# A change to a kernel

A Trainium2 kernel in Tile. Each change is traced through the code before it is run; then its result is given, and at the end why.

## The inputs

The reference program's inputs, by name, type and shape:

~~~text
x: float32 [8, 128, 64, 64]
L0_conv_off_w: float32 [27, 128, 3, 3]
L0_conv_off_b: float32 [27]
L0_conv_w: float32 [128, 128, 3, 3]
L0_conv_b: float32 [128]
L0_conv_gamma: float32 [128]
L0_conv_beta: float32 [128]
L1_conv_gate_w: float32 [4, 128]
L1_conv_gate_b: float32 [4]
L1_conv_gate_bias: float32 [4]
L1_conv_expert_w: float32 [4, 128, 128, 3, 3]
L1_conv_expert_b: float32 [4, 128]
L1_conv_shared_w: float32 [128, 128, 3, 3]
L1_conv_shared_b: float32 [128]
~~~

## The kernel

This version passes the check below. Parts that the changes do not touch are left out, as marked.

~~~python
from contextlib import ExitStack
import concourse.bass as bass
import concourse.tile as tile
from concourse import mybir
from concourse._compat import with_exitstack
from concourse.masks import make_identity
F32 = mybir.dt.float32
I32 = mybir.dt.int32
AF = mybir.ActivationFunctionType
ALU = mybir.AluOpType
AX = mybir.AxisListType
PSUM = bass.MemoryType.PSUM
DRAM = bass.MemoryType.DRAM
P = 128
H = W = 64
HW = H * W
HP = WP = H + 2
TAPS = 9
NT = HW // P
CH = 512
NCH = HW // CH
TPC = CH // P
TH = NT // 2
NQ = HP * WP // P
TQ = 4
MARGIN = WP + 1
NE = 4
TOPK = 2
GN_EPS = 1e-5
BN_EPS = 1e-5
REACH = 2
NR = 2 * REACH + 1
T = 4
Q = T + 2 * REACH
HALF = Q * Q
NCOL = 15
NROW = H // T
NB = NROW // 2
GT = 3
NGR = NCOL // GT
M = 3 * T
WB = W + 2
ROWPAD = REACH
NQI = H + 2 * ROWPAD
XSTEP = TAPS * T
YSTEP = TAPS * W
GROW = NR * YSTEP
EARLY = 2
BLOCK = "block"
OFF_AT = 16
XROW = (NCOL + 1) * T * XSTEP
JROW = Q * XROW
PLANE = 3 * WB
ROW = 3 * PLANE
# ... lines 55 to 73 left out
):
    nc = tc.nc
    B = x.shape[0]
    const = ctx.enter_context(tc.tile_pool(name="const", bufs=1))
    small = ctx.enter_context(tc.tile_pool(name="small", bufs=2))
    dram = ctx.enter_context(tc.tile_pool(name="dram", bufs=1, space=DRAM))
    gsel = const.tile([P, 32, 4], F32, name="gsel")
# ... lines 81 to 90 left out
    nhalf = const.tile([P, 1], F32, name="nhalf")
    nc.gpsimd.memset(nhalf, -0.5)
    db_sb = const.tile([P, 1], F32, name="db_sb")
    gamma_sb = const.tile([P, 1], F32, name="gamma_sb")
    beta_sb = const.tile([P, 1], F32, name="beta_sb")
    ydram = [dram.tile([P, HW], F32, name=f"yd{b}") for b in range(B)]
    ymv = const.tile([P, 2], F32, name="ymv")
    def rsqrt(dst, var, eps):
        ve = small.tile([P, 1], F32, name="ve")
        nc.vector.tensor_scalar(ve, var, eps, None, ALU.add)
        nc.gpsimd.tensor_tensor(dst, ve, nhalf, ALU.pow)
    def group_affine(ps_s, stats, scale=None, shift=None):
        mv = small.tile([P, 2], F32, name="mv")
        nc.vector.bn_aggr(mv, stats)
        pm = ps_s.tile([P, 4], F32, name="pm", tag="pss")
        nc.tensor.matmul(pm[:, 0:1], lhsT=gsel, rhs=mv[:, 0:1], start=True, stop=True)
        d = small.tile([P, 1], F32, name="d")
        nc.vector.tensor_tensor(d, mv[:, 0:1], pm[:, 0:1], ALU.subtract)
        e = small.tile([P, 1], F32, name="e")
        nc.vector.scalar_tensor_tensor(e, d, d, mv[:, 1:2], ALU.mult, ALU.add)
        pv = ps_s.tile([P, 4], F32, name="pv", tag="pss")
        nc.tensor.matmul(pv[:, 0:1], lhsT=gsel, rhs=e, start=True, stop=True)
        gm = small.tile([P, 1], F32, name="gm")
        nc.vector.tensor_tensor(gm, mv[:, 0:1], d, ALU.subtract)
        if scale is None:
            scale = small.tile([P, 1], F32, name="scale")
            shift = small.tile([P, 1], F32, name="shift")
        rsqrt(scale, pv[:, 0:1], GN_EPS)
        nc.vector.scalar_tensor_tensor(shift, gm, -1.0, scale, ALU.mult, ALU.mult)
        pooled = small.tile([P, 1], F32, name="pooled")
        nc.vector.tensor_tensor(pooled, d, scale, ALU.mult)
        return scale, shift, pooled
    def clear_border(t):
        nc.gpsimd.memset(t[:, 0, :], 0.0)
        nc.gpsimd.memset(t[:, HP - 1, :], 0.0)
        nc.gpsimd.memset(t[:, 1 : HP - 1, 0:1], 0.0)
        nc.gpsimd.memset(t[:, 1 : HP - 1, WP - 1 : WP], 0.0)
    def padded(pool, name):
        t = pool.tile([P, HP, WP], F32, name=name)
        clear_border(t)
        return t
    rowwise = [dram.tile([H, 27, W], F32, name=f"rowwise{b}") for b in range(B)]
    colwise = [dram.tile([TAPS, W, H], F32, name=f"colwise{b}") for b in range(B)]
    tables_y, tables_x = (
        [dram.tile([n], F32, name=f"tab{a}{i}") for i in range(2)]
# ... lines 136 to 138 left out
    steps = const.tile([P, NR], F32, name="steps")
    for r in range(NR):
        nc.gpsimd.memset(steps[:, r : r + 1], float(REACH - r))
    ones_r = const.tile([P, 1], F32, name="ones_r")
# ... lines 143 to 145 left out
    most = const.tile([P, B], F32, name="most")
    pads = [const.tile([P, NQI, W], F32, name=f"pad{i}") for i in range(2)]
    count_i = const.tile([1, 1], I32, name="count_i")
    def dense():
        with ExitStack() as st:
            st.enter_context(tc.manual_schedule())
            a1 = st.enter_context(tc.tile_pool(name="d1", bufs=1))
            a2 = st.enter_context(tc.tile_pool(name="d2", bufs=2))
            a3 = st.enter_context(tc.tile_pool(name="d3", bufs=2))
            a6 = st.enter_context(tc.tile_pool(name="d6", bufs=4))
            ps_c = st.enter_context(tc.tile_pool(name="ps_c", bufs=1, space=PSUM))
            ps_q = st.enter_context(tc.tile_pool(name="ps_q", bufs=3, space=PSUM))
            ps_y = st.enter_context(tc.tile_pool(name="ps_y", bufs=1, space=PSUM))
            picked = [a1.tile([P, NCOL, 2, Q, Q], F32, name=f"picked{i}") for i in range(2)]
# ... lines 160 to 162 left out
            offw_sb = a1.tile([P, TAPS, 32], F32, name="offw_sb")
            nc.gpsimd.memset(offw_sb[:, :, 27:32], 0.0)
            offu_sb = [a1.tile([P, 3, 32], F32, name=f"offu_sb{i}") for i in range(2)]
            offb_sb = a1.tile([P, 1], F32, name="offb_sb")
            nc.gpsimd.memset(offb_sb, 0.0)
            ident = a1.tile([P, P], F32, name="ident")
# ... lines 169 to 173 left out
            nudge = a1.tile([P, 2], F32, name="nudge")
# ... lines 175 to 183 left out
            combos = [a1.tile([P, H // 2, W], F32, name=f"combo{i}") for i in range(2)]
# ... lines 185 to 193 left out
            x_wts = [a1.tile([P, XROW], F32, name=f"xwts{i}") for i in range(3)]
            y_wts = [a1.tile([P, T, 3, W, 3], F32, name=f"ywts{i}") for i in range(2)]
            for t in y_wts:
                nc.gpsimd.memset(t, 0.0)
            samples = [a1.tile([P, 31, 3, WB], F32, name=f"samples{i}") for i in range(2)]
            dw_sb = a1.tile([P, TAPS, P], F32, name="dw_sb")
            ystats = a1.tile([P, B, NB + 1, 6], F32, name="ystats")
            ymvs = a1.tile([P, B, 2], F32, name="ymvs")
            count_f = a1.tile([1, 1], F32, name="count_f")
            nc.scalar.activation(count_f, nhalf[0:1], AF.Sigmoid)
            xts, ss, late = {}, {}, []
            bands = [(b, j) for b in range(B) for j in range(NB)]
            def pause(n):
                for _ in range(n):
                    yield
            def load_image(b):
                if b >= B:
                    return
                for q in range(4):
                    rows = slice(16 * q, 16 * q + 16)
                    nc.sync.dma_start(
                        out=pads[b % 2][:, ROWPAD + 16 * q : ROWPAD + 16 * q + 16],
                        in_=x[b].rearrange("c (h w) -> c h w", w=W)[:, rows],
                    )
                    yield from pause(4)
            def tables(b):
                if b == B:
                    return
                pad = pads[b % 2]
                yield from pause(12)
                stats = small.tile([P, NCH, 6], F32, name="stats")
                part = [
# ... lines 226 to 228 left out
                for c in range(NCH):
                    nc.vector.bn_stats(stats[:, c, :], part[c])
                    yield from pause(2)
                mv = small.tile([P, 2], F32, name="mv")
                nc.vector.bn_aggr(mv, stats)
                yield BLOCK
                pm = ps_c.tile([P, CH], F32, name="pm", tag="pc")
                nc.tensor.matmul(pm[:, 0:1], lhsT=gsel, rhs=mv[:, 0:1], start=True, stop=True)
                yield from pause(2)
                d = small.tile([P, 1], F32, name="d")
                nc.vector.tensor_tensor(d, mv[:, 0:1], pm[:, 0:1], ALU.subtract)
                ev = small.tile([P, 1], F32, name="e")
                nc.vector.scalar_tensor_tensor(ev, d, d, mv[:, 1:2], ALU.mult, ALU.add)
                gm = small.tile([P, 1], F32, name="gm")
                nc.vector.tensor_tensor(gm, mv[:, 0:1], d, ALU.subtract)
                yield BLOCK
                pv = ps_c.tile([P, CH], F32, name="pv", tag="pc")
                nc.tensor.matmul(pv[:, 0:1], lhsT=gsel, rhs=ev, start=True, stop=True)
                yield from pause(2)
                ve = small.tile([P, 1], F32, name="ve")
                nc.vector.tensor_scalar(ve, pv[:, 0:1], GN_EPS, None, ALU.add)
                yield from pause(3)
                scale = small.tile([P, 1], F32, name="scale")
                nc.gpsimd.tensor_tensor(scale, ve, nhalf, ALU.pow)
                yield from pause(8)
                shift = small.tile([P, 1], F32, name="shift")
                nc.vector.scalar_tensor_tensor(shift, gm, -1.0, scale, ALU.mult, ALU.mult)
                yield
                for c in range(0, NCH, 2):
# ... lines 258 to 260 left out
                    )
                    yield from pause(2)
                yield from pause(2)
                om = a1.tile([P, 2, HW // 4], F32, name="om", tag="om")
                omr = om[:, 0]
# ... lines 266 to 268 left out
                def combine(j):
# ... lines 270 to 273 left out
                    for half in range(2):
# ... lines 275 to 281 left out
                        )
                        yield from pause(2)
                combo_of = {1: combos[0], 2: combos[1], 0: combos[0], 3: combos[1]}
                weight_of = {
# ... lines 286 to 288 left out
                def tap(j, kx):
                    if kx == 1:
                        pcs[j] = ps_c.tile([P, CH], F32, name="pc", tag="pc")
                    lo, hi = max(0, 1 - kx), min(W, W + 1 - kx)
                    for q in range(4):
                        nc.tensor.matmul(
# ... lines 295 to 299 left out
                            start=(kx == 1), stop=(kx == 2),
                            skip_group_check=True,
                        )
                def taken(j):
                    return pcs.pop(j).rearrange("p (t w) -> p t w", w=W)
                def block(j):
                    yield BLOCK
                    for kx in (1, 0, 2):
                        tap(j, kx)
                    yield from pause(2)
                for j in (1, 2):
                    yield from combine(j)
# ... lines 312 to 323 left out
                yield
                by_rows = omr.rearrange("p (h w) -> p h w", w=W)
                turned = omc.rearrange("p w h -> p h w")
                if b:
                    nc.scalar.copy(turned, by_rows)
                else:
                    nc.scalar.copy(turned[:, 0 : H // 8], by_rows[:, 0 : H // 8])
                    nc.vector.tensor_copy(turned[:, H // 8 :], by_rows[:, H // 8 :])
                yield from pause(4)
                for j in range(4):
                    (nc.sync if b or j % 2 == 0 else nc.scalar).dma_start(
                        out=rowwise[b][H // 4 * j : H // 4 * (j + 1)].rearrange("h s w -> s h w"),
                        in_=omr[32 * j : 32 * j + 27].rearrange("p (h w) -> p h w", w=W),
                    )
                    (nc.gpsimd if b or j % 2 == 0 else nc.sync).dma_start(
                        out=colwise[b][:, :, H // 4 * j : H // 4 * (j + 1)],
                        in_=omc[32 * j + 9 : 32 * j + 18],
                    )
                nc.vector.tensor_reduce(
                    most[:, b : b + 1], omr, AX.X, ALU.max, apply_absolute_value=True
                )
                if b == 0:
                    for g in range(2):
                        pick(g)
                yield from pause(14)
                by_row = rowwise[b].rearrange("h (t k u) w -> h t k (u w)", t=3, k=3)
                for k in range(3):
                    lo, hi = max(0, k - 1), min(H, H + k - 1)
                    places = [(slice(lo, hi), slice(lo + 1 - k, hi + 1 - k), k)]
                    if k == 2:
                        places.append((slice(0, 1), slice(0, 1), 0))
                    if k == 0:
                        places.append((slice(H - 1, H), slice(H - 1, H), 2))
                    for outs, parts, v in places:
                        nc.sync.dma_start(out=raw_off[parts, v], in_=by_row[outs, 0::2, k])
                        parts = slice(W + parts.start, W + parts.stop)
                        (nc.gpsimd if b or k == 1 else nc.scalar).dma_start(
                            out=raw_off[parts, v, 0].rearrange("p (u h) -> p u h", u=3),
                            in_=colwise[b][k::3].rearrange("s w h -> w s h")[outs],
                        )
                if b == 0:
                    for _ in pixels(0):
                        pass
                yield from pause(30)
                def moved(side, t, *dims):
                    one = raw_off[sides[side], 0, t, 0:1]
                    step = {"v": [6 * W, 3], "j": [1, W], "u": [W + 1, 3]}
                    return bass.AP(
                        tensor=one.tensor, offset=one.offset - 1,
                        ap=[list(one.ap[0])] + [step[d] for d in dims],
                    )
                by_y, by_mask = (
                    t.rearrange("p (v j u) -> p v j u", v=3, u=3) for t in (dist[sides[0]], mask)
                )
                by_x = dist[sides[1]].rearrange("p (j u v) -> p j u v", v=3, u=3)
                for i in range(2):
                    nc.vector.tensor_scalar(
                        raw_off[:, 2 * i, 0], raw_off[:, 2 * i, 0], nudge[:, i : i + 1],
                        None, ALU.add,
                    )
                nc.vector.tensor_copy(by_y, moved(0, 0, "v", "j", "u"))
                nc.vector.tensor_copy(by_y[:, :, 0, 0], raw_off[sides[0], :, 0, 2 * W])
                nc.vector.tensor_copy(by_y[:, :, W - 1, 2], raw_off[sides[0], :, 0, W - 1])
                yield from pause(2)
                nc.vector.tensor_copy(by_x, moved(1, 0, "j", "u", "v"))
                nc.vector.tensor_copy(by_x[:, 0, 0], raw_off[sides[1], :, 0, 2 * W])
                nc.vector.tensor_copy(by_x[:, W - 1, 2], raw_off[sides[1], :, 0, W - 1])
                yield from pause(2)
                def tent(one, d, i, parts):
                    nc.scalar.activation(one, d, AF.Abs, bias=steps[parts, i : i + 1])
                    yield
                    nc.scalar.activation(one, one, AF.Relu, bias=1.0, scale=-1.0)
# ... lines 396 to 408 left out
                ):
                    nc.scalar.activation(out_, in_, AF.Sigmoid)
                yield from pause(2)
                work = a1.tile([P, NR, YSTEP], F32, name="work", tag="om")
                def store_y(i, n):
                    nc.sync.dma_start(
                        out=bass.AP(
                            tensor=y_table[b].tensor,
                            offset=y_table[b].offset + i * GROW + (NR - 1 - i) * YSTEP,
                            ap=[[GROW, H], [GROW - YSTEP, n], [1, YSTEP]],
                        ),
                        in_=work[sides[0], i : i + n],
                    )
                def edges(i):
                    for first, slot, left in ((0, NCOL * T, 0), (W - 2, NCOL * T + 2, W - Q)):
                        for c in range(2):
                            q = first + c + i - REACH - left
                            if 0 <= q < Q:
                                yield first + c, q, slot + c
                def to_table(engine, first, step, part):
                    engine.dma_start(
                        out=bass.AP(
                            tensor=x_table[b].tensor,
                            offset=x_table[b].offset + first,
                            ap=[[step, part.shape[0]], [JROW, part.shape[1]], [1, XSTEP]],
                        ),
                        in_=part,
                    )
                def store_x(i, j0, engines):
                    by_rows = work[W:P, i, j0 * XSTEP :].rearrange("p (j k) -> p j k", k=XSTEP)
                    parts = [
                        (slice(2 + c, W - 2, T), c + i, c, T * XSTEP) for c in range(T)
                    ]
                    pairs = {}
                    for w, q, slot in edges(i):
                        pairs.setdefault(w // T, []).append((w, q, slot))
                    for at in pairs.values():
                        w, q, slot = at[0]
                        parts.append((slice(w, w + len(at)), q, slot, XROW + XSTEP))
                    for k, (rows, q, slot, step) in enumerate(parts):
                        to_table(
                            engines[k % len(engines)],
                            j0 * JROW + q * XROW + slot * XSTEP, step, by_rows[rows],
                        )
                def store_early(j0, engines):
                    def block(rows, tents, j):
                        return early_x[rows, tents, j * XSTEP : (j + 1) * XSTEP]
                    k = 0
                    for j in range(j0, j0 + 2):
                        at = x_table[b].offset + j * JROW
                        for c in range(T):
                            engines[k % len(engines)].dma_start(
                                out=bass.AP(
                                    tensor=x_table[b].tensor,
                                    offset=at + c * XROW + c * XSTEP,
                                    ap=[[T * XSTEP, NCOL], [XROW, NR], [1, XSTEP]],
                                ),
                                in_=block(slice(2 + c, W - 2, T), slice(0, NR), j),
                            )
                            k += 1
                        for w in (0, 1, W - 2, W - 1):
                            mine = [
                                (i, q, slot) for i in range(NR) for v, q, slot in edges(i)
                                if v == w
                            ]
                            i, q, slot = mine[0]
                            engines[k % len(engines)].dma_start(
                                out=bass.AP(
                                    tensor=x_table[b].tensor,
                                    offset=at + q * XROW + slot * XSTEP,
                                    ap=[[0, 1], [XROW, len(mine)], [1, XSTEP]],
                                ),
                                in_=block(slice(w, w + 1), slice(i, i + len(mine)), j),
                            )
                            k += 1
                def masked(i):
                    nc.vector.tensor_tensor(work[0:W, i], work[0:W, i], mask, ALU.mult)
                if b:
                    for i in range(NR):
                        yield from tent(work[:, i], dist, i, slice(0, P))
                        yield from pause(5)
                        masked(i)
                        store_x(i, 0, (nc.sync,))
                        yield from pause(4)
                    store_y(0, NR)
                    return
                store_early(0, (nc.gpsimd, nc.gpsimd, nc.sync))
                load_x(0, nc.gpsimd, ((0, 8 * T), (NCOL * T, 4), (8 * T, 7 * T)))
                for i in range(NR):
                    for _ in tent(work[:, i], dist, i, slice(0, P)):
                        pass
                    masked(i)
                    store_y(i, 1)
                for k in range(2 * T):
                    load_y(0, k, nc.scalar if k % 2 else nc.sync)
                store_early(2, (nc.gpsimd,))
                load_x(1, nc.gpsimd)
                for k in range(2 * T):
                    load_y(1, k, nc.gpsimd)
                for i in range(NR):
                    store_x(i, 2 * EARLY, (nc.sync,))
            def load_y(g, k, engine):
                if g >= len(bands):
                    return
                b, j = bands[g]
                h, r = divmod(k, T)
                at = HALF * h + r * Q
                engine.dma_start(
                    out=y_wts[g % 2][at : at + NR * Q, r].rearrange("p a b c -> p (a b c)"),
                    in_=bass.AP(
                        tensor=y_table[b].tensor,
                        offset=y_table[b].offset + (2 * T * j + k) * GROW + (NR - 1) * YSTEP,
                        ap=[[GROW - YSTEP, NR], [0, Q], [1, YSTEP]],
                    ),
                )
# ... lines 524 to 539 left out
            def pick(g):
                b, j = bands[g]
                for h in range(2):
                    one = pads[b % 2][:, 2 * T * j + T * h : 2 * T * j + T * h + 1, 0:1]
                    nc.vector.tensor_copy(
                        picked[g % 2][:, :, h],
                        bass.AP(
                            tensor=one.tensor, offset=one.offset,
                            ap=[list(one.ap[0]), [T, NCOL], [W, Q], [1, Q]],
                        ),
                    )
            def pixels(g):
                xts[g] = a2.tile([P, NCOL, P], F32, name="xt")
                for c0 in range(0, NCOL, 4):
                    n = min(4, NCOL - c0)
                    pt = ps_c.tile([P, 4, P], F32, name="pt", tag="pc")
                    for c in range(n):
                        nc.tensor.transpose(
                            pt[:, c],
                            picked[g % 2][:, c0 + c].rearrange("p h y x -> p (h y x)"),
                            ident,
                        )
                    nc.scalar.copy(xts[g][:, c0 : c0 + n], pt[:, 0:n])
                    yield
            def width(q):
                return GT * T + 2 * (q in (0, NGR - 1))
            def weights(n):
                if n >= len(bands) * NGR:
                    return
                g, q = divmod(n, NGR)
                s = a6.tile([P, M, 3 * (GT * T + 2)], F32, name="s")
                by_x = x_wts[g % 3].rearrange("p (c m x) -> p m c x", m=M, x=3)
                by_y = y_wts[g % 2].rearrange("p r y w x -> p (r y) w x")
                main = GT * T * q
                parts = [(2 * (q == 0), main, 2 + main, GT * T)]
                if q == 0:
                    parts.append((0, NCOL * T, 0, 2))
                if q == NGR - 1:
                    parts.append((GT * T, NCOL * T + 2, W - 2, 2))
                for at, c, w, k in parts:
                    nc.vector.tensor_tensor(
                        s[:, :, 3 * at : 3 * (at + k)].rearrange("p m (c x) -> p m c x", x=3),
                        by_x[:, :, c : c + k], by_y[:, :, w : w + k], ALU.mult,
                    )
                ss[n] = s
            def sample(n):
                g, q = divmod(n, NGR)
                s, wide = ss.pop(n), 3 * width(q)
                pq = ps_q.tile([P, 2, CH], F32, name="pq")
                by_m = pq[:, :, 0 : M * wide].rearrange("p h (m k) -> p h m k", m=M)
                at = 0
                for c in range(GT * q, GT * q + GT):
                    k = 3 * (T + 2 * (c in (0, NCOL - 1)))
                    for h in range(2):
                        rows = slice(HALF * h, HALF * h + HALF)
                        nc.tensor.matmul(
                            by_m[:, h, :, at : at + k],
                            lhsT=xts[g][rows, c],
                            rhs=s[rows, :, at : at + k],
                            start=True, stop=True,
                        )
                    at += k
                t = samples[g % 2]
                one = t[:, 6:7, 0, 0:1]
                first = 0 if q == 0 else 2 + GT * T * q
                nc.scalar.copy(
                    bass.AP(
                        tensor=one.tensor, offset=one.offset + first,
                        ap=[
                            list(one.ap[0]), [M * PLANE, 2], [PLANE, M], [WB + 1, 3],
                            [1, width(q)],
                        ],
                    ),
                    by_m.rearrange("p h m (a x) -> p h m x a", x=3),
                )
                by_h = t[:, 6:30].rearrange("p (h m) x w -> p h m x w", h=2)
                if q == 0:
                    nc.vector.tensor_copy(by_h[:, :, :, 2, 1], by_m[..., 0])
                if q == NGR - 1:
                    nc.vector.tensor_copy(by_h[:, :, :, 0, W], by_m[..., wide - 1])
            def close(g):
                j = bands[g][1]
                t = samples[g % 2]
                inner = slice(1, W + 1)
                if j == 0:
                    nc.vector.tensor_copy(t[:, 5, :, inner], t[:, 6, :, inner])
                if j == NB - 1:
                    nc.vector.tensor_copy(t[:, 30, :, inner], t[:, 29, :, inner])
                else:
                    nc.vector.tensor_copy(
                        samples[(g + 1) % 2][:, 2:6, :, inner], t[:, 26:30, :, inner]
                    )
            def conv(g):
                b, j = bands[g]
                o = 2 * T * j - 1
                spans = (
                    [(0, 7)] if j == 0 else [(o, 8)] if j < NB - 1 else [(o, 5), (o + 5, 4)]
                )
                for e, (o, n) in enumerate(spans):
                    py = ps_y.tile([P, CH], F32, name="py")[:, 0 : n * W]
                    for i in range(TAPS):
                        yy, xx = divmod(i, 3)
                        m = 3 * (o + 1 - yy - 2 * T * j + 2) + yy
                        nc.tensor.matmul(
                            py,
                            lhsT=dw_sb[:, 3 * (2 - yy) + 2 - xx],
                            rhs=samples[g % 2][:, m : m + 3 * n - 2 : 3, xx, 1 : W + 1],
                            start=(i == 0), stop=(i == TAPS - 1),
                        )
                        yield
                    y = a3.tile([P, CH], F32, name="y")[:, 0 : n * W]
                    nc.scalar.activation(y, py, AF.Identity, bias=db_sb)
                    late.append((nc.vector.bn_stats, ystats[:, b, j + e, :], y))
                    nc.sync.dma_start(out=ydram[b][:, o * W : (o + n) * W], in_=y)
            STATS = 30
            made, later = tables(0), tables(1)
            for _ in load_image(0):
                pass
            raw = combos[0].rearrange("p h w -> p (h w)")
            raw_w = raw[:, 0 : TAPS * 27].rearrange("p (k s t) -> p k s t", s=3, t=TAPS)
            raw_b = raw[0:1, TAPS * 27 : TAPS * 27 + 27].rearrange("p (s t) -> p s t", t=TAPS)
            nc.sync.dma_start(out=raw_w.rearrange("p k s t -> p k (s t)"), in_=off_w)
            nc.sync.dma_start(out=raw_b.rearrange("p s t -> p (s t)"), in_=off_b)
            reversed_w = offw_sb[:, :, 0:27].rearrange("p k (s t) -> p k s t", t=TAPS)
            offb_row = raw[0:1, TAPS * 30 : TAPS * 33]
            reversed_b = offb_row.rearrange("p (s t) -> p s t", t=TAPS)
            for k in range(TAPS):
                nc.scalar.copy(reversed_w[:, :, :, k], raw_w[:, :, :, TAPS - 1 - k])
            for k in range(TAPS):
                nc.scalar.copy(reversed_b[:, :, k], raw_b[:, :, TAPS - 1 - k])
            for j in range(4):
                nc.sync.dma_start(out=offb_sb[32 * j : 32 * j + 27], in_=offb_row)
            for t in tables_x:
                nc.sync.dma_start(
                    out=t.rearrange("(p n) -> p n", p=P),
                    in_=y_wts[1].rearrange("p r y w x -> p (r y w x)"),
                )
            def reach():
                near = a1.tile([P, B], F32, name="near")
                nc.vector.tensor_scalar(near, most, float(REACH), None, ALU.is_lt)
                pn = ps_c.tile([P, CH], F32, name="pn", tag="pc")[:, 0:B]
                nc.tensor.matmul(pn[0:1], lhsT=ones_r, rhs=near, start=True, stop=True)
                nc.vector.tensor_reduce(count_f, pn[0:1], AX.X, ALU.add)
                nc.vector.tensor_copy(count_i, count_f)
            u1, u2 = offu_sb
            nc.gpsimd.tensor_tensor(u2, offw_sb[:, 0:3], offw_sb[:, 6:9], ALU.add)
            nc.gpsimd.tensor_tensor(u1, u2, offw_sb[:, 3:6], ALU.add)
            nc.gpsimd.tensor_tensor(u2, u2, offw_sb[:, 3:6], ALU.subtract)
            for u in offu_sb:
                nc.scalar.activation(u, u, AF.Copy, scale=0.5)
            nc.sync.dma_start(out=dw_sb, in_=dw)
            for t, src in ((db_sb, db), (gamma_sb, gamma), (beta_sb, beta)):
                nc.sync.dma_start(out=t, in_=src)
            for _ in load_image(1):
                pass
            for _ in made:
                pass
            for _ in range(STATS):
                next(later)
            AHEAD = 3
            for n in range(AHEAD):
                weights(n)
            made = later
            loads, asked = iter(()), False
            PIXELS, BLOCKS = (0, 1, 5, 6), (3, 8)
            def put_off():
                for f, *args in late:
                    f(*args)
                late.clear()
            def tick():
                nonlocal asked
                next(loads, None)
                if not asked:
                    asked = next(made, None) == BLOCK
            for g in range(len(bands) + 1):
                b, j = bands[g] if g < len(bands) else (B, 0)
                if j == NB - 2:
                    for _ in made:
                        pass
                    asked = False
                    made = tables(b + 2) if b + 2 < B else iter(())
                turned = pixels(g + 1) if g + 1 < len(bands) else iter(())
                for q in range(NGR):
                    if g < len(bands):
                        weights(g * NGR + q + AHEAD)
                        sample(g * NGR + q)
                        if q == 0:
                            load_x(g + 2, nc.gpsimd)
                        if q in (2, 3):
                            for k in range(T * (q - 2), T * (q - 1)):
                                load_y(g + 2, k, nc.gpsimd)
                    if q == 1:
                        put_off()
                    tick()
                taps = conv(g - 1) if g else iter(())
                twice = 2 if g and bands[g - 1][1] == NB - 1 else 1
                for done, _ in enumerate(taps):
                    part, odd = divmod(done, twice)
                    if odd == 0 and part in PIXELS:
                        next(turned, None)
                    if odd == 0 and part in BLOCKS and asked:
                        asked = False
                        tick()
                    for _ in range((2 if twice == 1 else 1) + (done % 2 or g < NB)):
                        tick()
                    if odd == 0 and part == 4:
                        if g + 2 < len(bands):
                            pick(g + 2)
                        if j == NB - 3:
                            loads = load_image(b + 2)
                for _ in turned:
                    pass
                if g == 0:
                    pick(2)
                if g < len(bands):
                    late.append((close, g))
                xts.pop(g - 1, None)
                if j == 1 and b:
                    nc.vector.bn_aggr(ymvs[:, b - 1], ystats[:, b - 1])
                if (b, j) == (B - 1, 1):
                    reach()
            put_off()
            nc.vector.bn_aggr(ymvs[:, B - 1], ystats[:, B - 1])
            mstats = a1.tile([P, 6], F32, name="mstats")
            nc.vector.bn_stats(mstats, ymvs[:, :, 0])
            vsum = a1.tile([P, 1], F32, name="vsum")
            nc.vector.tensor_reduce(vsum, ymvs[:, :, 1], AX.X, ALU.add)
            nc.vector.bn_aggr(ymv, mstats)
# ... lines 768 to 770 left out
    def general():
        with ExitStack() as st:
            a1 = st.enter_context(tc.tile_pool(name="g1", bufs=1))
            a2 = st.enter_context(tc.tile_pool(name="g2", bufs=2))
            gp = st.enter_context(tc.tile_pool(name="gp", bufs=8))
            ap4 = st.enter_context(tc.tile_pool(name="ap4", bufs=4))
            gdram = st.enter_context(tc.tile_pool(name="gdram", bufs=1, space=DRAM))
            ps_s = st.enter_context(tc.tile_pool(name="ps_s", bufs=1, space=PSUM))
            ps_o = st.enter_context(tc.tile_pool(name="ps_o", bufs=1, space=PSUM))
            ps_x = st.enter_context(tc.tile_pool(name="ps_x", bufs=1, space=PSUM))
            ps_t = st.enter_context(tc.tile_pool(name="ps_t", bufs=2, space=PSUM))
            ps_y = st.enter_context(tc.tile_pool(name="ps_y", bufs=2, space=PSUM))
            ystats = a1.tile([P, B * NCH, 6], F32, name="ystats")
            ident = a1.tile([P, P], F32, name="ident")
            make_identity(nc, ident)
            offw_sb = a1.tile([P, TAPS, 27], F32, name="offw_sb")
# ... lines 787 to 791 left out
            base = a1.tile([P, NT, 27], F32, name="base")
            gi = a1.tile([P, NT, 3, 3], I32, name="gi", tag="fl_i")
            bb = a1.tile([P, 27], F32, name="bb")
# ... lines 795 to 801 left out
            gj = a1.tile([P, NT, 3, 3], I32, name="gj", tag="fl_i")
# ... lines 803 to 812 left out
            tables = [gdram.tile([MARGIN + HP * WP, 4 * P], F32, name=f"table{i}") for i in range(2)]
            views = [t.rearrange("r (s c) -> r s c", c=P) for t in tables]
            rest = HP * WP - NQ * P
            zeros = a1.tile([MARGIN, P], F32, name="zeros")
# ... lines 817 to 825 left out
            dw_sb = a1.tile([P, TAPS, P], F32, name="dw_sb")
            nc.sync.dma_start(out=dw_sb, in_=dw)
            def prepare(b, made):
# ... lines 829 to 832 left out
                stats = small.tile([P, NCH, 6], F32, name="stats")
# ... lines 834 to 840 left out
                wts = a2.tile([P, NT, TAPS, 4], F32, name="wts")
                idx = a2.tile([P, NT, TAPS], I32, name="idx")
                for h in range(2):
                    po = ps_o.tile([P, TH, 27], F32, name="po")
                    for c in range(TH // TPC):
                        pc = ps_o.tile([27, CH], F32, name="pc")
# ... lines 847 to 856 left out
                        oc = a2.tile([27, CH], F32, name="oc", bufs=1)
# ... lines 858 to 864 left out
                    om = a1.tile([P, TH, 27], F32, name="om")
# ... lines 866 to 870 left out
                    fl_i = a1.tile([P, TH, 18], I32, name="fl_i")
                    nc.vector.tensor_copy(fl_i, pos)
                    fl = a1.tile([P, TH, 18], F32, name="fl")
                    nc.vector.tensor_copy(fl, fl_i)
                    up = a1.tile([P, TH, 18], F32, name="up")
# ... lines 876 to 880 left out
                    lin = a1.tile([P, TH, TAPS], F32, name="lin")
# ... lines 882 to 885 left out
                    wy = a1.tile([P, TH, 18], F32, name="wy")
                    nc.vector.tensor_tensor(wy[:, :, 0:9], up[:, :, 0:9], msk, ALU.mult)
                    nc.vector.tensor_tensor(wy[:, :, 9:18], pos[:, :, 0:9], msk, ALU.mult)
                    for s in range(4):
                        dy, dx = divmod(s, 2)
                        nc.vector.tensor_tensor(
                            wts[:, ts, :, s],
                            wy[:, :, 9 * dy : 9 * dy + 9],
                            (pos if dx else up)[:, :, 9:18],
                            ALU.mult,
                        )
# ... lines 897 to 899 left out
                for q in range(0, NQ, TQ):
                    n = min(TQ, NQ - q)
                    tq = a2.tile([P, TQ, P], F32, name="tq")
                    for q4 in range(0, n, 4):
                        n4 = min(4, n - q4)
                        px = ps_x.tile([P, 4, P], F32, name="px")
# ... lines 906 to 916 left out
            def sample(b, wts, idx, between):
                for g in range(NCH):
                    py = ps_y.tile([P, CH], F32, name="py")
                    for k in range(TAPS):
                        pt = ps_t.tile([P, TPC, P], F32, name="pt")
                        for j in range(TPC):
                            t = g * TPC + j
                            quad = gp.tile([P, 4 * P], F32, name="quad")
# ... lines 925 to 930 left out
                            acc = ap4.tile([P, P], F32, name="acc")
# ... lines 932 to 940 left out
                        val = ap4.tile([P, CH], F32, name="val", bufs=2)
# ... lines 942 to 945 left out
                    y = a2.tile([P, CH], F32, name="yg")
                    nc.scalar.activation(y, py, AF.Identity, bias=db_sb)
                    nc.vector.bn_stats(ystats[:, b * NCH + g, :], y)
                    nc.sync.dma_start(out=ydram[b][:, g * CH : (g + 1) * CH], in_=y)
                    next(between, None)
                    next(between, None)
            made = {}
            for _ in prepare(0, made):
                pass
            for b in range(B):
                between = prepare(b + 1, made) if b + 1 < B else iter(())
                sample(b, *made.pop(b), between)
                for _ in between:
                    pass
            nc.vector.bn_aggr(ymv, ystats)
    def layer1():
        yscale = small.tile([P, 1], F32, name="yscale")
        rsqrt(yscale, ymv[:, 1:2], BN_EPS)
        nc.vector.tensor_tensor(yscale, yscale, gamma_sb, ALU.mult)
        yshift = small.tile([P, 1], F32, name="yshift")
        nc.vector.tensor_tensor(yshift, ymv[:, 0:1], yscale, ALU.mult)
        nc.vector.tensor_tensor(yshift, beta_sb, yshift, ALU.subtract)
        with ExitStack() as st:
            st.enter_context(tc.manual_schedule())
            b1 = st.enter_context(tc.tile_pool(name="b1", bufs=1))
            b2 = st.enter_context(tc.tile_pool(name="b2", bufs=2))
            ps_s = st.enter_context(tc.tile_pool(name="ps_s", bufs=1, space=PSUM))
            ps_m = st.enter_context(tc.tile_pool(name="ps_m", bufs=7, space=PSUM))
            NG = 4
            TR = H // 2 // NG
            ident = b1.tile([P, P], F32, name="ident")
# ... lines 977 to 981 left out
            lower = b1.tile([P, NE, NE], F32, name="lower")
# ... lines 983 to 990 left out
            x1s = inside[0], b1.tile([P, HW], F32, name="x1")
            xts = inside[1], b1.tile([P, HW], F32, name="xt")
            def load(b):
                if b >= B:
                    return
                x1, xt = x1s[b % 2], xts[b % 2]
                for q in range(4):
                    part = slice(q * HW // 4, (q + 1) * HW // 4)
                    nc.sync.dma_start(out=x1[:, part], in_=ydram[b][:, part])
                    nc.sync.dma_start(out=xt[:, part], in_=x[b, :, part])
                loaded[b] = x1, xt
            load(0)
            sw_sb = b1.tile([P, TAPS, P], F32, name="sw_sb")
            ew_sb = b1.tile([P, NE, TAPS, P], F32, name="ew_sb")
            gw_sb = b1.tile([P, NE], F32, name="gw_sb")
            gb_sb = b1.tile([P, NE], F32, name="gb_sb")
            gbias_sb = b1.tile([P, NE], F32, name="gbias_sb")
            eb_sb = b1.tile([P, NE], F32, name="eb_sb")
            sb_sb = b1.tile([P, 1], F32, name="sb_sb")
# ... lines 1010 to 1020 left out
            def prepare(b, made):
                x1, xt = loaded.pop(b)
                stats = small.tile([P, NCH, 6], F32, name="stats")
                for c in range(NCH + 2):
                    if c < NCH:
                        y = x1[:, c * CH : (c + 1) * CH]
                        nc.scalar.activation(y, y, AF.Relu, bias=yshift, scale=yscale)
                        adder = nc.gpsimd if b or c % 2 == 0 else nc.vector
                        adder.tensor_tensor(y, y, xt[:, c * CH : (c + 1) * CH], ALU.add)
                    if c > 1:
# ... lines 1031 to 1034 left out
                mv = small.tile([P, 2], F32, name="mv")
                nc.vector.bn_aggr(mv, stats)
                yield
                pm = ps_s.tile([P, 4], F32, name="pm", tag="pss")
                nc.tensor.matmul(pm[:, 0:1], lhsT=gsel, rhs=mv[:, 0:1], start=True, stop=True)
                yield
                d = small.tile([P, 1], F32, name="d")
                nc.vector.tensor_tensor(d, mv[:, 0:1], pm[:, 0:1], ALU.subtract)
                ev = small.tile([P, 1], F32, name="e")
                nc.vector.scalar_tensor_tensor(ev, d, d, mv[:, 1:2], ALU.mult, ALU.add)
                gm = small.tile([P, 1], F32, name="gm")
                nc.vector.tensor_tensor(gm, mv[:, 0:1], d, ALU.subtract)
                yield
                pv = ps_s.tile([P, 4], F32, name="pv", tag="pss")
                nc.tensor.matmul(pv[:, 0:1], lhsT=gsel, rhs=ev, start=True, stop=True)
                yield
                scale = small.tile([P, 1], F32, name="scale")
                rsqrt(scale, pv[:, 0:1], GN_EPS)
                yield
                shift = small.tile([P, 1], F32, name="shift")
                nc.vector.scalar_tensor_tensor(shift, gm, -1.0, scale, ALU.mult, ALU.mult)
                pooled = small.tile([P, 1], F32, name="pooled")
                nc.vector.tensor_tensor(pooled, d, scale, ALU.mult)
                inv = small.tile([P, 1], F32, name="inv")
                nc.vector.reciprocal(inv, scale)
                def normalise(c):
                    nc.scalar.activation(
                        pad2[:, 1 + 8 * c : 9 + 8 * c, 1 : W + 1],
                        x1[:, c * CH : (c + 1) * CH].rearrange("p (h w) -> p h w", w=W),
                        AF.Identity, bias=shift, scale=scale,
                    )
                yield
                pg = ps_s.tile([P, NE], F32, name="pg", tag="pss")
                nc.tensor.matmul(
                    pg, lhsT=pooled.to_broadcast([P, P]), rhs=gw_sb, start=True, stop=True
                )
                normalise(0)
                yield
                score = small.tile([P, NE], F32, name="score")
# ... lines 1074 to 1077 left out
                biased = small.tile([P, NE], F32, name="biased")
# ... lines 1079 to 1081 left out
                ahead = small.tile([P, NE, NE], F32, name="ahead")
                nc.vector.tensor_tensor(ahead, others, mine, ALU.is_equal)
                nc.vector.tensor_tensor(ahead, ahead, lower, ALU.mult)
                more = small.tile([P, NE, NE], F32, name="more")
# ... lines 1086 to 1089 left out
                rank = small.tile([P, NE], F32, name="rank")
                nc.vector.tensor_reduce(rank, ahead, AX.X, ALU.add)
                wd = small.tile([P, NE], F32, name="wd")
# ... lines 1093 to 1095 left out
                tot = small.tile([P, 1], F32, name="tot")
# ... lines 1097 to 1099 left out
                mb = small.tile([P, NE], F32, name="mb")
                nc.vector.tensor_tensor(mb, eb_sb, wd, ALU.mult)
                bmix = small.tile([P, 1], F32, name="bmix")
# ... lines 1103 to 1106 left out
                vs = [b1.tile([P, 4 * TR, WP], F32, name="v", bufs=6) for _ in range(NG)]
                def transform(g, which, engine):
# ... lines 1109 to 1113 left out
                    elif which == 2:
                        engine.tensor_tensor(v[:, 3 * TR :], even, odd, ALU.subtract)
                    else:
                        engine.tensor_tensor(
                            v[:, 0 : 2 * TR], pad2[:, r : r + 2 * TR],
                            pad2[:, r + 2 : r + 2 * TR + 2], ALU.subtract,
                        )
                wmix = b2.tile([P, 3, 3, P], F32, name="wmix")
                u1 = b2.tile([P, 3, P], F32, name="u1")
                u2 = b2.tile([P, 3, P], F32, name="u2")
                if b == 0:
# ... lines 1125 to 1127 left out
                    transform(0, 2, nc.gpsimd)
                for kx in range(3) if b == 0 else (slice(0, 3),):
                    part = wmix[:, :, kx]
                    for e in range(NE):
                        nc.vector.scalar_tensor_tensor(
                            part, experts[:, e, :, kx], wd[:, e : e + 1],
                            part if e else shared[:, :, kx], ALU.mult, ALU.add,
                        )
                        if b:
                            normalise(4 + e)
                            yield
                    if b or kx == 1:
                        nc.vector.scalar_tensor_tensor(
                            wmix[:, 1, 1], ident, inv, wmix[:, 1, 1], ALU.mult, ALU.add
# ... lines 1142 to 1149 left out
                for g in range(NG):
                    if b or g:
                        transform(g, 1, nc.vector)
                        transform(g, 2, nc.vector)
# ... lines 1154 to 1158 left out
            while 0 not in made:
                next(first)
            for b in range(B):
                load(b + 2)
                ahead_of = prepare(b + 1, made) if b + 1 < B else iter(())
                vs, us, bmix = made.pop(b)
                for g in range(NG):
                    yo = b2.tile([P, TR, 2, W], F32, name="yo")
                    part = {}
                    def collect(j, pc, g=g, b=b, yo=yo, part=part, bmix=bmix):
                        if j == 1:
                            part["t"] = b2.tile([P, TR, W], F32, name="t1")
                            nc.scalar.activation(part["t"], pc, AF.Identity, bias=bmix, scale=0.5)
                        elif j == 2:
                            for name, sign in (("s", 0.5), ("d", -0.5)):
                                part[name] = b2.tile([P, TR, W], F32, name=name + "12")
# ... lines 1175 to 1177 left out
                        elif j == 0:
                            nc.vector.tensor_tensor(yo[:, :, 0], pc, part["s"], ALU.add)
                        else:
                            nc.vector.tensor_tensor(yo[:, :, 1], part["d"], pc, ALU.subtract)
                            n = 2 * TR * W
# ... lines 1183 to 1186 left out
                    def product(j, kx, pc):
                        rows = {
                            0: slice(0, 2 * TR, 2), 1: slice(2 * TR, 3 * TR),
                            2: slice(3 * TR, 4 * TR), 3: slice(1, 2 * TR, 2),
                        }[j]
                        nc.tensor.matmul(
                            pc, lhsT=us[j][:, kx], rhs=vs[g][:, rows, kx : kx + W],
                            start=(kx == 0), stop=(kx == 2),
                        )
                    order = (1, 2, 0, 3)
                    pcs = {}
                    if b == g == 0:
                        pcs = {j: ps_m.tile([P, TR, W], F32, name="pc") for j in order}
# ... lines 1200 to 1202 left out
                    for j in order:
                        pc = pcs.get(j)
                        if pc is None:
                            pc = ps_m.tile([P, TR, W], F32, name="pc")
# ... lines 1207 to 1212 left out
                        if b == 0:
                            next(first, None)
                        for _ in range(3 if j == 3 else 2):
                            next(ahead_of, None)
                for _ in ahead_of:
                    pass
            for f, *args in todo:
                f(*args)
# ... lines 1221 to 1226 left out
def kernel(**inputs):
# ... lines 1228 to 1252 left out
    ]
    nc = _bacc.Bacc("TRN2", target_bir_lowering=False, num_devices=1)
    arrays, args = {}, []
    for name, v in laid:
        v = _np.ascontiguousarray(v)
        arrays[f"in_{name}_dram"] = v
        args.append(
            nc.dram_tensor(
# ... lines 1261 to 1263 left out
    args.append(
        nc.dram_tensor(
# ... lines 1266 to 1273 left out
~~~

## The check

Each version is built for the chip and then run in the instruction-level simulator with its race detector on. The run must end, and the outputs must be finite and agree with the reference within bounds. A version can fail by a data race, a semaphore race, a deadlock, NaN or inf, wrong values, a read of memory that it has not written, or a refusal by the build. The simulator fills memory that was never written with NaN and refuses most reads of bytes that still belong to an earlier tile. Tile gives a tile its slot at its first write; tiles of one tag take their slots in the order in which the code first writes them, while other ready work may be reordered; a deadlock over slots is found when the kernel is built.

## Change 1, to the kernel above

~~~diff
--- before.py
+++ after.py
@@ -345,7 +345,7 @@
                 if b == 0:
                     for g in range(2):
                         pick(g)
-                yield from pause(14)
+                yield from pause(12)
                 by_row = rowwise[b].rearrange("h (t k u) w -> h t k (u w)", t=3, k=3)
                 for k in range(3):
                     lo, hi = max(0, k - 1), min(H, H + k - 1)
@@ -364,7 +364,7 @@
                 if b == 0:
                     for _ in pixels(0):
                         pass
-                yield from pause(30)
+                yield from pause(20)
                 def moved(side, t, *dims):
                     one = raw_off[sides[side], 0, t, 0:1]
                     step = {"v": [6 * W, 3], "j": [1, W], "u": [W + 1, 3]}
@@ -486,10 +486,10 @@
                 if b:
                     for i in range(NR):
                         yield from tent(work[:, i], dist, i, slice(0, P))
-                        yield from pause(5)
+                        yield from pause(3)
                         masked(i)
-                        store_x(i, 0, (nc.sync,))
-                        yield from pause(4)
+                        store_x(i, 0, (nc.sync, nc.sync, nc.gpsimd))
+                        yield from pause(2)
                     store_y(0, NR)
                     return
                 store_early(0, (nc.gpsimd, nc.gpsimd, nc.sync))
@@ -612,15 +612,12 @@
                     ),
                     by_m.rearrange("p h m (a x) -> p h m x a", x=3),
                 )
-                by_h = t[:, 6:30].rearrange("p (h m) x w -> p h m x w", h=2)
-                if q == 0:
-                    nc.vector.tensor_copy(by_h[:, :, :, 2, 1], by_m[..., 0])
-                if q == NGR - 1:
-                    nc.vector.tensor_copy(by_h[:, :, :, 0, W], by_m[..., wide - 1])
             def close(g):
                 j = bands[g][1]
                 t = samples[g % 2]
                 inner = slice(1, W + 1)
+                nc.vector.tensor_copy(t[:, 6:30, 2, 1], t[:, 6:30, 0, 0])
+                nc.vector.tensor_copy(t[:, 6:30, 0, W], t[:, 6:30, 2, W + 1])
                 if j == 0:
                     nc.vector.tensor_copy(t[:, 5, :, inner], t[:, 6, :, inner])
                 if j == NB - 1:
@@ -651,7 +648,6 @@
                     nc.scalar.activation(y, py, AF.Identity, bias=db_sb)
                     late.append((nc.vector.bn_stats, ystats[:, b, j + e, :], y))
                     nc.sync.dma_start(out=ydram[b][:, o * W : (o + n) * W], in_=y)
-            STATS = 30
             made, later = tables(0), tables(1)
             for _ in load_image(0):
                 pass
@@ -694,13 +690,13 @@
                 pass
             for _ in made:
                 pass
-            for _ in range(STATS):
-                next(later)
+            while next(later) != BLOCK:
+                pass
             AHEAD = 3
             for n in range(AHEAD):
                 weights(n)
             made = later
-            loads, asked = iter(()), False
+            loads, asked = iter(()), True
             PIXELS, BLOCKS = (0, 1, 5, 6), (3, 8)
             def put_off():
                 for f, *args in late:
@@ -730,7 +726,6 @@
                                 load_y(g + 2, k, nc.gpsimd)
                     if q == 1:
                         put_off()
-                    tick()
                 taps = conv(g - 1) if g else iter(())
                 twice = 2 if g and bands[g - 1][1] == NB - 1 else 1
                 for done, _ in enumerate(taps):
@@ -740,7 +735,7 @@
                     if odd == 0 and part in BLOCKS and asked:
                         asked = False
                         tick()
-                    for _ in range((2 if twice == 1 else 1) + (done % 2 or g < NB)):
+                    for _ in range(3 + (g < NB) if twice == 1 else 1 + done % 2):
                         tick()
                     if odd == 0 and part == 4:
                         if g + 2 < len(bands):
~~~

### Trace

1. The diff, hunk by hunk.
 - `pause(14)` becomes 12, `pause(30)` becomes 20. These move the `raw_off` loads and later work in `tables`.
 - The `if b:` loop gets shorter pauses, and `store_x` uses `(nc.sync, nc.sync, nc.gpsimd)`: `work`, `x_table`.
 - `sample` loses two PSUM reads of `pq`. `close` gains two SBUF copies in `samples`, planes 6:30.
 - `STATS` goes. `later` runs to its first `BLOCK`, with `asked` True.
 - The tick per `q` goes. Ticks per tap change. These touch tag "pc" in `ps_c` (one slot), `loads` and `made`.

2. Pauses of 12 and 20. Only emission order moves. The loads read `rowwise[b]` and `colwise[b]`, whose stores precede them in the same generator. `raw_off` is read after its loads in that generator. Each dependency still points backward, so the framework's waits cover it. The same holds in the tent loop: `tent`, then `masked(i)`, then `store_x(i, ...)`, with `store_y(0, NR)` last. Lines after `tent` are left out, but its place is unchanged.

3. `store_x` on gpsimd. `work[W:P, i, 0:]` has 576 elements, giving `j`=16 by `k`=36. The four main parts start at rows 2+c and end before 62 in steps of 4: 15 rows each, so [15,16,36] in 144-byte runs, 240 runs. Edge parts have one or two rows. Is that legal on gpsimd? It is fp32 to fp32 between SBUF and DRAM with no transpose, and the partition step stays in dim 0. The Trainium skill's DMA page makes only the plain transpose HWDGE-only, so the move is legal.

4. Can two queues make stores unordered with `load_x`? The skill's DMA page states that placement on one queue never ordered data, and only the completion semaphore does. Each DMA here is a tracked access to a `work` tile and an `x_table` tile, so it gets its own wait. Program order: `tables(b+1)` is drained at `j == NB - 2`, g=8b+6, before `load_x(g + 2, ...)` first asks for band 8(b+1). In reverse, `tables(b+2)` starts at 8b+6, after the last load for image b was issued at g=8b+5. The DRAM buffer is reused only behind those reads.

5. Could the gpsimd stores close a cycle? They wait for ACT and DVE instructions emitted earlier. Loads behind them feed weights emitted later. Every edge points backward in emission order, so there is no cycle.

6. What do the new `close` copies read? The ACT copy writes address `first + x*(WB+1) + w`, with WB=66, inside a plane of 198.
 - q=0: first=0, width 14. x=0,w=0 gives address 0, row 0 column 0, holding `by_m[..., 0]`. That is the value the old copy put at row 2, column 1.
 - q=2 (middle): first=26, width 12. Row 1 gets columns 27 to 38.
 - q=4: first=50, width 14. x=2,w=13 gives 134+63=197, row 2 column 65 = `W + 1`, holding k=3*13+2=41=`wide - 1`. The old copy put that at row 0, column 64.
 Dims `[M * PLANE, 2], [PLANE, M]` cover planes 6 to 29, all 24. Both sources are written in every plane and hold the same values. The destinations are untouched by the ACT copies: row 2 starts at column 2, row 0 ends at 63.

7. Is a destination read before `close` fills it? `late.append((close, g))` ends iteration g, and `put_off()` runs at q==1 of iteration g+1, before `conv(g)` in that iteration. The last band is closed too, because the `q` loop runs also at g=len(bands). Inside `close` the two fixes precede the copies of plane 6 to 5, 29 to 30, and 26:30 to the other buffer's 2:6, so halos inherit fixed columns. `conv` reads only columns 1 to 64; scratch columns 0 and 65 never reach it.

8. Are the copies safe on VectorE? They are fp32 SBUF to SBUF, [P,24] with step 198, all 128 partitions. The VectorE page warns that a two-port copy breaks if output overlaps input. Here source offsets are 0 and 197 and destination offsets 133 and 64 modulo 198, so no element is shared. Neighbours on DVE that read the results get a wait. `samples[g % 2]` is rewritten by `sample(g+2)`, emitted after `conv(g)`. For `pq`, the ACT copy is now the only reader, so one wait is removed along with its cause.

9. First stop of `later`. Yields: 12, then 8*2=16, making 28; after `bn_aggr` the 29th is `BLOCK`. The old constant 30 thus ran one step further, past the matmul into `pm`, and relied on the q ticks of g=0 for its read. Now nothing holds "pc" when g=0 emits `pixels(1)`, and `asked` True matches the state. At g=0 `taps` is empty, so no tick occurs; at g=1, part 3, `asked` is cleared and the matmul is emitted.

10. Can `pt` be asked for while `pm`, `pv` or `pc` awaits an unemitted read? `PIXELS` are parts 0,1,5,6; `BLOCKS` are 3,8. The printed blocks need three ticks: matmul with the first yield, second yield, then the reads.
 - Part 3, `twice`=1, g>=8: 1 + 3 (part 3) + 3 (part 4) = 7 before part 5. With g<8: 1+4+4=9.
 - Part 8, `twice`=1, g>=8: 1+3=4 before part 0 of the next band. With g<8: 5.
 - Part 3, `twice`=2: done 6 to 9 give 1+1+2+1+2=7.
 - Part 8, `twice`=2: done 16,17 give 1+1+2=4.
 The part-8 window was 1+2+5=8 at its smallest, so losing the q ticks halves it, yet 4 still exceeds 3. `turned` has four chunks (15 columns by 4), all taken at parts 0,1,5,6, so its closing loop allocates nothing more, except at g=0.

11. The four convolution blocks: `block(j)` yields BLOCK, emits the taps, pauses two, and returns on the third tick. The consumers of `taken(j)` are in left-out lines. If they follow at once, four ticks suffice; a longer evacuation is not visible. This stays a residual doubt.

12. `load_image(b + 2)`: DMAs at its ticks 1,5,9,13. After part 4 of `NB - 3`, parts 5 to 8 give 12 ticks for g>=8 and 16 for g<8. In the first case the fourth DMA goes at the first tick of the next band. `tables(b + 2)` starts there with `pause(12)`, so its first `bn_stats` comes at tick 13. Every pad row is loaded first. The last `pick` of image b (g+2=8b+7) is emitted just before `loads` is set, so pads are not overwritten early.

13. Drain at `j == NB - 2`: `turned` of the previous band is exhausted, so the remaining blocks can take "pc" in turn, each read before the next. `reach()` runs at (B-1, 1), after `tables(B-1)` was drained at band 6 of image B-2; `most` is complete and "pc" free of it.

14. Weighing. The riskiest new access is the read of `t[:, 6:30, 2, W + 1]`; the ACT copy with `[WB + 1, 3]` and `first`=50 writes exactly that column, and `put_off()` precedes `conv`. The narrowest margin is the part-8 window, four ticks against three. No printed line yields a fault; a build deadlock on "pc" through the left-out evacuation is the remaining possibility. The forecast is a pass.

Verdict before the run: it passes the check (chance of passing: 86 in 100).

### Result

The version passed the check.

## Why change 1 passed

A near version deadlocked:

~~~text
DeadlockException: Deadlock detected!
Tile pt_585 (needed by I-586, InstMatmult from kernel.py::557) is waiting for a slot of tag 'pc' of pool 'ps_c' (bufs=1); all of that tag's slots are held by pm_513.
Tile s_622 (needed by I-623, InstTensorTensor from kernel.py::580) is waiting for a slot of tag 's' (without tag= or offset=, a tile's tag is its name) of pool 'd6' (bufs=4); all of that tag's slots are held by s_545, s_560, s_574, s_610.
If the tiles on a line above must be live at the same time, raise bufs= for their tag or give some of them another tag.
  line 1265, in kernel: with _tile.TileContext(nc) as tc:
~~~

From that version to this one:

~~~diff
--- before.py
+++ after.py
@@ -649,5 +649,4 @@
                     late.append((nc.vector.bn_stats, ystats[:, b, j + e, :], y))
                     nc.sync.dma_start(out=ydram[b][:, o * W : (o + n) * W], in_=y)
-            STATS = 30
             made, later = tables(0), tables(1)
             for _ in load_image(0):
@@ -692,11 +691,11 @@
             for _ in made:
                 pass
-            for _ in range(STATS):
-                next(later)
+            while next(later) != BLOCK:
+                pass
             AHEAD = 3
             for n in range(AHEAD):
                 weights(n)
             made = later
-            loads, asked = iter(()), False
+            loads, asked = iter(()), True
             PIXELS, BLOCKS = (0, 1, 5, 6), (3, 8)
             def put_off():
~~~

The easiest place to break was the single slot of tag "pc", when g=0 emits `pixels(1)`. `tables(1)` reaches `yield BLOCK` at its 29th `next` (12 + 16 + 1). `while next(later) != BLOCK` stops there, before the matmul into `pm`, and `asked` set to True makes every `tick()` skip `made` until a part in `BLOCKS`, first met at part 3 of g=1.

The near version kept `STATS = 30`. The 30th `next` emitted that matmul, and its read, the subtract into `d`, was left for later ticks. With the tick per `q` removed and `taps` empty, g=0 gives no tick. Its message matches: `pt_585` waits while `pm_513` holds "pc". Likely, `s_545`, `s_560` and `s_574` are the three tiles ahead and `s_610` is the first of g=1. `s_622` needs a slot that only a sample matmul queued behind the transposes frees, and the read of `pm` sits on VectorE behind `s_622`, closing the ring.

The kernel before change 1 also ran 30 steps, but the `tick()` calls in the `q` loop of g=0 emitted the read before `pixels(1)`. The rule comes from the code and the message: a one-slot tile's last read should be emitted before the next tile of its tag is written, or the in-order queues can close on it, as they did here.

The trace in hindsight. Step 9 decided it: it counted 29 steps to `BLOCK`, saw that the old 30 "relied on the q ticks of g=0", and showed the slot empty at `pixels(1)`. Step 10's windows recount correctly (7, 9, 4 and 5 ticks, with three needed). Step 11 rested on left-out lines, the evacuation after `taken(j)`; the pass settles that doubt for the build. Step 9's count assumes no yield in the left-out lines of `tables`. The pass shows steps 3 and 6 to 8 held in the simulator; the chip was not run.

To carry over. When ticks are removed from an interleaved schedule over a one-slot PSUM tag, count where each generator stands at every hand-over, start-up included, and check that the held tile's read is emitted before the other user's first write.
